# A change to a kernel

A Trainium2 kernel in raw Bass. Each change is traced through the code before it is run; then its result is given, and at the end why.

## The inputs

From the reference program:

~~~python
kernel_name = 'mk_gnn_ffn_d2_gnn_r8_2f459b'
~~~

The reference program's inputs, by name, type and shape:

~~~text
x: float32 [6250, 256]
src: int32 [200000]
dst: int32 [200000]
L0_gnn_W: float32 [256, 256]
L0_gnn_attn_l: float32 [4, 64]
L0_gnn_attn_r: float32 [4, 64]
L0_gnn_bias: float32 [256]
L0_ffn_gate_w: float32 [256, 8]
L0_ffn_gate_b: float32 [8]
L0_ffn_w1: float32 [8, 256, 1024]
L0_ffn_b1: float32 [8, 1024]
L0_ffn_w2: float32 [8, 1024, 256]
L0_ffn_b2: float32 [8, 256]
L1_gnn_W0: float32 [256, 256]
L1_gnn_b0: float32 [256]
L1_gnn_g0: float32 [256]
L1_gnn_bt0: float32 [256]
L1_gnn_W1: float32 [256, 256]
L1_gnn_b1: float32 [256]
L1_gnn_g1: float32 [256]
L1_gnn_bt1: float32 [256]
L1_ffn_Wr: float32 [256, 8]
L1_ffn_br: float32 [8]
L1_ffn_ln_g: float32 [8, 256]
L1_ffn_ln_b: float32 [8, 256]
L1_ffn_W1: float32 [8, 256, 1024]
L1_ffn_b1: float32 [8, 1024]
L1_ffn_W2: float32 [8, 1024, 256]
L1_ffn_b2: float32 [8, 256]
~~~

## The kernel

This version passes the check below. Parts that the changes do not touch are left out, as marked.

~~~python
import math
from contextlib import ExitStack
import numpy as np
import concourse.bass as bass
from concourse import mybir
F32 = mybir.dt.float32
I32 = mybir.dt.int32
BF16 = mybir.dt.bfloat16
F16 = mybir.dt.float16
ALU = mybir.AluOpType
ACT = mybir.ActivationFunctionType
AX_X = mybir.AxisListType.X
RMAX = bass.bass_isa.ReduceOp.max
P = 128
D = 256
# ... lines 16 to 19 left out
TB = 7
# ... lines 21 to 26 left out
EB = 256
# ... lines 28 to 36 left out
assert NKEPT % UN == 0
PCH = math.ceil(PAIRS / P)
PCOL = PCH * P
AW = 264
# ... lines 41 to 57 left out
WIN = 8
KEYS = NT * WIN
# ... lines 60 to 69 left out
BK = math.ceil(BP / P)
BCOL = BK * P
OR = 16
PG = 4
LB = 8
AT = NT * P
assert NVB * VB == NBP * EB and NVB <= P
assert KEYS <= 512 and BP % OR == 0 and UNITS % UR == 0
assert NG * TB == NT
# ... lines 79 to 93 left out
def build(nc, x, src, dst, g0_w, g0_al, g0_ar, g0_bias, f0_gw, f0_gb, f0_w1, f0_b1, f0_w2, f0_b2,
# ... lines 95 to 100 left out
    table0 = nc.dram_tensor("table0", [NT * P, AW], F32).ap()
    counts = nc.dram_tensor("counts", [VT * P, AT], F16).ap()
    x_kept = nc.dram_tensor("x_kept", [NT * P, D], F32).ap()
    edge_rows = nc.dram_tensor("edge_rows", [NKEPT * EB, AW], F32).ap()
# ... lines 105 to 108 left out
    with ExitStack() as ctx:
        ctx.enter_context(nc.allow_non_contiguous_dma(reason="a few short index and bias loads"))
        def sb(name, shape, dt=F32):
            return ctx.enter_context(nc.sbuf_tensor(name, shape, dt))
# ... lines 113 to 120 left out
        psum_all = ctx.enter_context(nc.psum_tensor("banks", [P, 8 * 512], F32))
        psum = [psum_all[:, i * 512:(i + 1) * 512] for i in range(8)]
        xres = sb("xres", [P, NT, D])
        xflat = xres[:, :, :].rearrange("p t d -> p (t d)")
        arena = sb("arena", [P, ARENA])
# ... lines 126 to 129 left out
        acc_flat = room(NT * AW)
# ... lines 131 to 134 left out
        got = room(UN * 2 * AW).rearrange("p (u j n) -> p u j n", u=UN, j=2)
        msg = room(RB * 2 * AW).rearrange("p (u j n) -> p u j n", u=RB, j=2)
        wproj = room(KC * AW).rearrange("p (c n) -> p c n", c=KC)
# ... lines 138 to 153 left out
        assert W2W <= y_at
# ... lines 155 to 160 left out
        a_ring = arena[:, ring_at:ring_at + AT].bitcast(F16).rearrange("p (u a n) -> p u a n", u=2, a=NT)
        wgcn_at = ARENA - KC * D
        assert ring_at + AT <= used[0]
# ... lines 164 to 169 left out
        rings = sb("rings", [P, TB * (D + AW)])
        y_ring = rings[:, 0:TB * D].rearrange("p (t d) -> p t d", t=TB)
        yt_ring = sb("yt_ring", [P, 3, D])
        stage_flat = rings[:, TB * D:]
        stage = stage_flat.rearrange("p (t d) -> p t d", t=TB)
        onehot_t = stage_flat[:, 0:RB * P].bitcast(BF16).rearrange("p (u j n) -> p u j n", u=RB, j=2)
        hmid = rings[:, 0:2 * FF].rearrange("p (s c n) -> p s c n", s=2, c=FC)
        x_in = rings[:, 2 * FF:2 * FF + 2 * D].rearrange("p (s d) -> p s d", s=2)
        y_out = rings[:, 2 * FF + 2 * D:2 * FF + 4 * D].rearrange("p (s d) -> p s d", s=2)
# ... lines 179 to 213 left out
        with nc.Block() as block:
# ... lines 215 to 237 left out
            def _(sp):
# ... lines 239 to 247 left out
                done = 0
                while done < rowsp:
                    n = min(P, rowsp - done)
                    lo = E + 4 * done
# ... lines 252 to 254 left out
                    done += n
# ... lines 256 to 268 left out
        piota = acc_flat[:, base + 8:base + 8 + PCOL]
# ... lines 270 to 280 left out
        trow = acc_flat[0:1, b4 + 2 * PCH * EB:b4 + 2 * PCH * EB + PCOL]
        trow2 = acc_flat[0:1, base + 8 + PCOL:base + 8 + PCOL + PAIRS + 4]
        assert b4 + 2 * PCH * EB + PCOL <= NT * AW
        with nc.Block() as block:
# ... lines 285 to 298 left out
            def _(pool):
# ... lines 300 to 304 left out
                link(pool.iota(piota, pattern=[[1, PCOL]], base=0, channel_multiplier=0,
# ... lines 306 to 316 left out
            def _(dve):
# ... lines 318 to 330 left out
                link(dve.tensor_scalar(ind, piota, pstart, None, ALU.is_ge))
# ... lines 332 to 336 left out
                for h in range(2):
                    link(dve.tensor_copy(trow[:, h * (PCOL // 2):(h + 1) * (PCOL // 2)],
# ... lines 339 to 341 left out
                for group, lo in ((KEPT, 0), (LIVE, NKEPT)):
                    own_ = trow[:, lo:lo + STEPS * len(group)].rearrange("p (s u) -> p u s", u=len(group))
# ... lines 344 to 418 left out
        def project(tag, width, w_sb, rows_of, evac, load, n_load, before=None, n_before=0, store=None):
# ... lines 420 to 440 left out
                @block.scalar
                def _(act):
                    rows = rows_of.get("act")
                    def fill(eng, s, k, u):
                        wait(eng, s["t"], k - TB + 1)
                        rows(eng, s, k, u)
                    def body(i):
                        for u in range(TB):
                            if rows:
                                rows_ahead(act, fill, i, u)
                            if "act" in evac:
                                evac["act"](act, s, i, u)
                    if rows:
                        for u in range(AHEAD):
                            fill(act, s, u, u)
                    groups(act, body)
                @block.vector
                def _(dve):
                    rows = rows_of.get("dve")
                    if before:
                        before(dve, s)
                    def transposed(i, u):
                        k = i * TB + u
                        dve.wait_ge(s["t"], k + 1)
                        wait(dve, s["f"], k - 1)
                        dve.tensor_copy(yt_ring[:, TURN[u], :], psum[TURN[u]][:, 0:D]).then_inc(s["yt"], 1)
                    def body(i):
                        for u in range(TB):
                            if rows:
                                rows_ahead(dve, rows, i, u)
                            transposed(i, u)
                            if "dve" in evac:
                                if u:
                                    evac["dve"](dve, s, i, u - 1)
                                elif not (isinstance(i, int) and i == 0):
                                    evac["dve"](dve, s, i - 1, TB - 1)
                    if rows:
                        for u in range(AHEAD):
                            rows(dve, s, u, u)
                    groups(dve, body)
                    if "dve" in evac:
                        evac["dve"](dve, s, NG - 1, TB - 1)
                @block.tensor
                def _(pe):
                    pe.wait_ge(s["w"], n_load)
                    wait(pe, s["b"], n_before)
                    def turn(i, u):
                        k = i * TB + u
                        pe.wait_ge(s["y"], k + 1)
                        wait(pe, s["yt"], k - 1)
                        for c in range(KC):
                            last = pe.transpose(psum[TURN[u]][:, c * P:(c + 1) * P],
                                                cols(y_ring[:, u, :], c), ident[:, :])
                        last.then_inc(s["t"], 1)
                    def product(i, u):
                        k = i * TB + u
                        pe.wait_ge(s["yt"], k + 1)
                        wait(pe, s["e"], k - 1)
                        for c in range(KC):
                            last = pe.matmul(psum[3 + TURN[u]][:, 0:width], yt_ring[:, TURN[u], c * P:(c + 1) * P],
                                             w_sb[:, c, 0:width], start=(c == 0), stop=(c == KC - 1))
                        last.then_inc(s["f"], 1)
                    def body(i):
                        for u in range(TB):
                            turn(i, u)
                            if u:
                                product(i, u - 1)
                            elif not (isinstance(i, int) and i == 0):
                                product(i - 1, TB - 1)
                    groups(pe, body)
                    product(NG - 1, TB - 1)
        def layernorm_rows(act, s, t, u):
            act.activation(y_ring[:, u, :], xflat[:, bass.ds(t * D, D)], ACT.Identity,
                           bias=own(nmr, t), scale=own(rstd, t)).then_inc(s["y"], 1)
        def attend_and_count():
            at = [0]
            def tmp(width):
                at[0] += width
                return arena[:, at[0] - width:at[0]]
            block16 = tmp(AT).bitcast(F16).rearrange("p (u a n) -> p u a n", u=2, a=NT)
# ... lines 521 to 529 stand in the diff
            vlow, th_t = tmp(VT), tmp(VT)
            wnum, wlow, pstart = tmp(WG), tmp(WG), tmp(WG)
            pcol, wcol, ccol, lowcol, c4 = (tmp(BK) for _ in range(5))
            cidx, c4_i = tmp(BK).bitcast(I32), tmp(BK).bitcast(I32)
            assert at[0] <= NT * AW
            at[0] = NT * AW + 4 * PCOL
            onehot_at = at[0]
            tmp(UN * EB + UN * 2 * AW)
# ... lines 538 to 544 stand in the diff
            at[0] = onehot_at
            last_i, last_f, crow = tmp(NCH)[0:1, :].bitcast(I32), tmp(NCH)[0:1, :], tmp(NCH)[0:1, :]
            below = tmp(NCH)
            srcf, rel = arena[:, 0:BCOL], arena[:, BCOL:2 * BCOL]
            src_i, dst_i = srcf.bitcast(I32), rel.bitcast(I32)
            assert 2 * BCOL <= AT
            bf = arena[:, msg_at:msg_at + BCOL]
            bf_i = bf.bitcast(I32)
            er_at = peak_at - NT * (HEADS + 8)
            assert max(at[0], gat_at) <= er_at
            ptab = arena[0:1, ARENA - BP:].bitcast(I32)
# ... lines 556 to 562 stand in the diff
                return min(P, NW - g * P)
            in_, c_, v_, pe_, g_, t_ = (sem("count_" + n) for n in ("in", "c", "v", "pe", "g", "t"))
            mark = {}
            Q = NCH // 4
            ROWS = [(b, n, min(512, BCOL - 512 * n)) for n, b in enumerate((0, 1, 2, 3, 6))]
            assert ROWS[-1][2] > 0 and 512 * len(ROWS) >= BCOL
            def count_sp(sp):
                    sp.dma_start(last_i.rearrange("a (b c) -> a b c", c=1),
                                 dst_pad.rearrange("(a b c) -> a b c", a=1, c=CH)[:, :, CH - 1:CH]).then_inc(in_, 16)
                    sp.dma_start(th_i[0:NVB, :], dst_pad.rearrange("(k e) -> k e", e=VB)[:, 0:1]).then_inc(in_, 16)
            def count_dve(dve):
                    link = Chain(dve, v_)
                    dve.wait_ge(c_, 7)
                    dve.wait_ge(in_, 32)
                    link(dve.tensor_copy(last_f, last_i))
                    link(dve.tensor_tensor(last_f, last_f, crow, ALU.add))
                    mark["last"] = link.n
                    link(dve.tensor_copy(th[0:NVB, :], th_i[0:NVB, :]))
                    link(dve.tensor_tensor(th[0:NVB, :], th[0:NVB, :], pnum[0:NVB, :], ALU.add))
                    link(dve.tensor_scalar(th_t[0:NVB, :], vlow[0:NVB, :], -1.0, th[0:NVB, :], ALU.mult, ALU.add))
                    link(dve.tensor_tensor(later[0:NVB, :, :],
                                           iota_n[0:NVB, :].unsqueeze(1).broadcast_to([NVB, VT, P]),
                                           th_t[0:NVB, :].unsqueeze(2).broadcast_to([NVB, VT, P]), ALU.is_ge))
                    link(dve.tensor_copy(ones16, ones[:, 0:1]))
                    link(dve.tensor_copy(first16, tile_one[:, :]))
                    link(dve.tensor_copy(ident16[:, :], ident[:, :]))
                    link(dve.tensor_scalar(p1, pnum, 1.0, None, ALU.add))
                    mark["later"] = link.n
                    dve.wait_ge(pe_, 1)
                    for g in range(WG):
                        for h in range(4):
                            link(dve.tensor_scalar(below[:, h * Q:(h + 1) * Q], psum[h][:, 0:Q], wlow[:, g:g + 1], None,
                                                   ALU.is_lt))
                        link(dve.reduce_sum(pstart[:, g:g + 1], below, AX_X))
                    link(dve.tensor_tensor(pstart, pstart, wnum, ALU.add))
                    for g in range(WG):
                        link(dve.tensor_scalar(ind[:, g, :], piota, pstart[:, g:g + 1], None, ALU.is_ge))
                    mark["ind"] = link.n
                    dve.wait_ge(pe_, 2)
                    link(dve.tensor_scalar(real_of[:, 0, :], psum[4][:, 0:VT], -1.0, p1, ALU.mult, ALU.add))
                    link(dve.tensor_scalar(real_of[:, 1, :], real_of[:, 0, :], float(P), None, ALU.add))
                    mark["real"] = link.n
                    dve.wait_ge(pe_, 3)
                    link(dve.tensor_copy(wcol, psum[5][:, 0:BK]))
                    link(dve.tensor_tensor(ccol, pcol, wcol, ALU.subtract))
                    link(dve.tensor_scalar(cidx, ccol, float(NCH - 1), None, ALU.min))
                    mark["cidx"] = link.n
                    link(dve.tensor_scalar(c4_i, cidx, 4, None, ALU.arith_shift_right))
# ... lines 611 to 617 stand in the diff
                        link(dve.tensor_copy(trow[:, 512 * n:512 * n + w], psum[b][0:1, 0:w]))
                    link(dve.tensor_copy(ptab, trow[:, 0:BP]))
                    link(dve.tensor_scalar(ztab, ptab.rearrange("p (g u) -> p u g", u=PG)[:, PG - 1, :],
                                           UW.bit_length() - 1, None, ALU.arith_shift_right))
                    link(dve.tensor_scalar(ztab, ztab, 1, None, ALU.add))
                    link(dve.tensor_scalar(ptab, ptab, 7, 9, ALU.bitwise_and, ALU.logical_shift_left))
                    for g in range(WG):
                        lo = (g * P + UW - 1) // UW
                        n = height(g) // UW
                        first = 1 if g == 0 else 0
                        col = psum[4 if g < 4 else 7][0:1, (g % 4) * P:(g % 4) * P + height(g)]
                        link(dve.tensor_copy(etab[:, lo - 1 + first:lo - 1 + n],
                                             col.rearrange("p (n u) -> p u n", u=UW)[:, 0, first:n]))
                    link(dve.memset(etab[:, UNITS - 1:UNITS], BP))
                    dve.wait_ge(g_, 32 * BK)
                    link(dve.tensor_copy(rel, dst_i))
                    link(dve.tensor_tensor(by_pair(rel), by_pair(rel),
                                           lowcol.unsqueeze(2).broadcast_to([P, BK, CH]), ALU.subtract))
                    link(dve.tensor_scalar(bf_i, src_i, P - 1, None, ALU.bitwise_and))
                    link(dve.tensor_copy(bf, bf_i))
                    link(dve.tensor_scalar(src_i, src_i, ~127, None, ALU.bitwise_and))
                    link(dve.tensor_copy(srcf, src_i))
                    link(dve.scalar_tensor_tensor(out=srcf, in0=srcf, scalar=WIN / P, in1=rel,
                                                  op0=ALU.mult, op1=ALU.add))
                    link(dve.tensor_scalar(bad, rel, float(WIN), None, ALU.is_ge))
                    link(dve.scalar_tensor_tensor(out=bad, in0=rel, scalar=0.0, in1=bad, op0=ALU.is_lt, op1=ALU.add))
                    link(dve.scalar_tensor_tensor(out=srcf, in0=bad, scalar=8192.0, in1=srcf,
                                                  op0=ALU.mult, op1=ALU.add))
                    link(dve.memset(blank, 0.0))
                    mark["cooked"] = link.n
# ... lines 648 to 654 stand in the diff
                        last = pe.matmul(psum[h][:, 0:Q], ones[0:1, :], last_f[:, h * Q:(h + 1) * Q],
                                         start=True, stop=True)
                    last.then_inc(pe_, 1)
                    pe.wait_ge(v_, mark["later"])
                    for t in range(VT):
                        last = pe.matmul(psum[4][:, t:t + 1], later[0:NVB, t, :], ones16[0:NVB, :],
                                         start=True, stop=True)
                    last.then_inc(pe_, 1)
                    pe.wait_ge(v_, mark["ind"])
                    def counted(g):
                        return (ones16 if g else first16)[0:height(g), :]
                    for k in range(BK):
                        for g in range(WG):
                            last = pe.matmul(psum[5][:, k:k + 1], ind[0:height(g), g, k * P:(k + 1) * P], counted(g),
                                             start=(g == 0), stop=(g == WG - 1))
                    last.then_inc(pe_, 1)
                    pe.wait_ge(v_, mark["real"])
                    for b, n, w in ROWS:
                        for g in range(WG):
                            pe.matmul(psum[b][0:1, 0:w], counted(g), ind[0:height(g), g, 512 * n:512 * n + w],
                                      start=(g == 0), stop=(g == WG - 1))
                    for g in range(WG):
                        last = pe.matmul(psum[4 if g < 4 else 7][0:1, (g % 4) * P:(g % 4 + 1) * P], pstart[:, g:g + 1],
                                         ident[:, :], start=True, stop=True)
                    last.then_inc(pe_, 1)
                    pe.wait_ge(v_, mark["cooked"])
                    for n in range(2 * BK):
                        k, a = n // 2, n % 2
                        if n >= 8:
                            pe.wait_ge(t_, n - 7)
                        pe.transpose(psum[n % 8][:, 0:P], by_pair((srcf, bf)[a])[:, k, :],
                                     ident[:, :]).then_inc(pe_, 1)
            def count_rows(pool):
                    link = Chain(pool, c_)
                    def count(out, pattern, step):
                        link(pool.iota(out, pattern=pattern, base=0, channel_multiplier=step,
                                       allow_small_or_imprecise_dtypes=True))
                    count(crow, [[1, NVB], [0, VB // CH]], 0)
                    count(pnum, [[0, 1]], 1)
                    count(vlow, [[P, VT]], 0)
                    count(wnum, [[P, WG]], 1)
                    count(wlow, [[WIN * P, WG]], WIN)
                    count(pcol, [[P, BK]], 1)
                    count(piota, [[1, BCOL]], 0)
            def fetch_pairs(pool):
                    pool.wait_ge(pe_, 4)
                    pool.wait_ge(v_, mark["cidx"])
                    for k in range(BK):
                        for a, table in ((src_i, src_pad), (dst_i, dst_pad)):
                            pool.indirect_dma_start(out=by_pair(a)[:, k, :], out_offset=None,
                                                    in_=table.rearrange("(b e) -> b e", e=CH),
                                                    in_offset=bass.IndirectOffsetOnAxis(ap=cidx[:, k:k + 1], axis=0)
                                                    ).then_inc(g_, 16)
            hot, done, copied, zeroed = (sem("fill_" + n) for n in ("hot", "done", "copied", "zeroed"))
            clear = sem("clear")
            stored = [sem(f"fill_stored{u}") for u in range(2)]
            by_bank = psum_all[:, :].rearrange("p (b n) -> p b n", b=8)
            def unit(u):
                r = u % UR
                return by_bank[:, UW * r:UW * (r + 1), 0:KEYS]
            def load_many(eng, table, lo, n, low, high, why=None):
                return nc.values_load_multi_w_load_instructions(
                    table[0:1, lo:lo + n], engines=(eng,), min_val=low, max_val=high,
                    skip_runtime_bounds_check_because=why)[1]
# ... lines 719 to 734 stand in the diff
            def fill_pe(pe):
                    pe.wait_ge(v_, mark["cooked"])
                    for p in range(BP):
                        if p % 16 == 0:
                            at_ = load_many(mybir.EngineType.PE, ptab, p, 16, 0, 7 * 512,
                                            "masked to 7 << 9 when the table was made")
                            need = load_many(mybir.EngineType.PE, ztab, p // PG, 16 // PG, 1, UNITS)
# ... lines 742 to 748 stand in the diff
                        act.wait_ge(copied, UNITS_PER_TILE * (t + 1))
                        act.dma_start(counts[t * P:(t + 1) * P, :],
                                      block16[:, t % 2, :, :].rearrange("p a n -> p (a n)")).then_inc(stored[t % 2], 16)
                    act.wait_ge(v_, mark["cooked"])
                    for u in range(UR):
                        act.wait_ge(t_, 2 * BK)
                        act.copy(unit(u), blank.unsqueeze(1).broadcast_to([P, UW, KEYS])).then_inc(zeroed, 1)
                    for u in range(UNITS):
                        t, j = divmod(u, UNITS_PER_TILE)
                        if j == 0:
                            ends = load_many(mybir.EngineType.Activation, etab, u, UNITS_PER_TILE, 1, BP)
                            if t >= 2:
                                act.wait_ge(stored[t % 2], 16 * (t // 2))
                        act.wait_ge(done, ends[j])
                        act.copy(block16[:, t % 2, :, j * UW * WIN:(j + 1) * UW * WIN].rearrange(
                                     "p a (b v) -> p b a v", b=UW),
                                 unit(u).rearrange("p b (a v) -> p b a v", v=WIN)).then_inc(copied, 1)
                        if u + UR < UNITS:
                            act.wait_ge(copied, u + 1)
                            act.copy(unit(u), blank.unsqueeze(1).broadcast_to([P, UW, KEYS])).then_inc(zeroed, 1)
                        if j == 0 and t:
                            store(t - 1)
                    store(VT - 1)
                    for u in range(2):
                        act.wait_ge(stored[u], 16 * (VT // 2))
                    act.copy(acc_flat[:, 0:AT], blank[:, 0:1].broadcast_to([P, AT])).then_inc(clear, 1)
            tag, gw, mw = "gat_walk", AW, MW
            s_oh, s_t, s_ht, s_b, s_z, s_w, s_m, s_a, s_acc, s_c, s_one = (
                sem(tag + "_" + n) for n in ("oh", "t", "ht", "b", "z", "w", "m", "a", "acc", "c", "one"))
            s_g = [sem(f"{tag}_g{u}") for u in range(UN)]
            s_ld = [sem(f"{tag}_ld{u}") for u in range(UN)]
            s_st = [sem(f"{tag}_st{u}") for u in range(UN)]
            KROUNDS = NKEPT // UN
            zt = small[:, :].rearrange("p (u j h) -> p u j h", u=RB, j=2)
            banks_t = [psum[u % 2][:, 0:EB] for u in range(UN)]
            banks_e = [psum[2 + u % 2][:, 0:16].rearrange("p (j h) -> p j h", j=2) for u in range(UN)]
            banks_a = [psum[4 + u % RB] for u in range(UN)]
            def final(i):
                return isinstance(i, int) and i == STEPS - 1
            def steps(eng, body):
                body(0)
                with eng.Fori(1, STEPS - 1) as i:
                    body(i)
                body(STEPS - 1)
            def tiles_of(eng, i, kind, table):
                words = nc.values_load_multi_w_load_instructions(
                    table[0:1, bass.ds(i * (UN // 4), UN // 4)], engines=(kind,), min_val=0, max_val=(1 << 24) - 1,
                    skip_runtime_bounds_check_because="four tile numbers, each a count of at most NT - 1, in six bits each")[1]
                return lambda u: eng.snap((words[u // 4] // (1 << (6 * (u % 4)))) % 64)
            def fetch(pool, u, pair):
                    for j in range(2):
                        pool.indirect_dma_start(out=got[:, u, j, :], out_offset=None, in_=table0,
                                                in_offset=bass.IndirectOffsetOnAxis(
                                                    ap=src_sb[:, 2 * pair + j:2 * pair + j + 1], axis=0)
                                                ).then_inc(s_g[u], 16)
            def fetch_edges(pool):
                    for n in range(NKEPT):
                        i, u = divmod(n, UN)
                        wait(pool, s_st[u], 16 * i)
                        fetch(pool, u, n)
                    for i in range(STEPS):
                        for u in LIVE:
                            if i:
                                pool.wait_ge(s_m, UN * (i - 1) + u + 1)
                            else:
                                pool.wait_ge(s_st[u], 16 * KROUNDS)
                            fetch(pool, u, pair_of(i, u))
            def keep_sp(sp):
                    for n in range(NKEPT):
                        i, u = divmod(n, UN)
                        sp.wait_ge(s_g[u], 32 * (i + 1))
                        sp.dma_start(edge_rows[n * EB:(n + 1) * EB, :].rearrange("(j p) d -> p j d", p=P),
                                     got[:, u, :, :]).then_inc(s_st[u], 16)
                    for u in range(UN):
                        sp.wait_ge(s_st[u], 16 * KROUNDS)
            def walk_sp(sp):
                    def load(i, u):
                        wait(sp, s_m, UN * (i - 1) + u + 1)
                        sp.dma_start(got[:, u, :, :], edge_rows[bass.ds(pair_of(i, u) * EB, EB), :].rearrange(
                            "(j p) d -> p j d", p=P)).then_inc(s_ld[u], 16)
# ... lines 829 to 846 left out
            def walk_dve(dve):
                    def make_onehot(i, u):
                        c = 2 * pair_of(i, u)
                        dve.tensor_tensor(onehot[:, u, :, :], iota_n[:, :].unsqueeze(1).broadcast_to([P, 2, P]),
                                          dst_sb[:, bass.ds(c, 2)].unsqueeze(2).broadcast_to([P, 2, P]),
                                          ALU.is_equal).then_inc(s_oh, 1)
                    def score_sum(i, u):
# ... lines 854 to 859 left out
                        dve.tensor_tensor(zt[:, u % RB, :, :], got[:, u, :, D:AW], banks_e[u], ALU.add).then_inc(s_c, 1)
# ... lines 861 to 868 left out
                    def messages(i, u, j):
                        if j == 0:
                            dve.wait_ge(s_w, UN * i + u + 1)
                        done = dve.tensor_tensor(
                            msg[:, u % RB, j, 0:D].rearrange("p (h d) -> p h d", h=HEADS),
                            got[:, u, j, 0:D].rearrange("p (h d) -> p h d", h=HEADS),
                            msg[:, u % RB, j, D:GW].unsqueeze(2).broadcast_to([P, HEADS, HD]), ALU.mult)
                        if j == 1:
                            done.then_inc(s_m, 1)
                    def collect(i, u, t):
# ... lines 879 to 881 left out
                        cell = arena[:, bass.ds(t * AW, mw)]
                        dve.tensor_tensor(cell, cell, banks_a[u][:, 0:mw], ALU.add).then_inc(s_acc, 1)
                    dve.memset(msg[:, :, :, GW:AW], 1.0).then_inc(s_one, 1)
# ... lines 885 to 979 left out
        def dense_walk(tag, bias):
# ... lines 981 to 991 left out
            with nc.Block() as block:
# ... lines 993 to 1041 left out
                def _(dve):
                    flat = real_of[:, :, :].rearrange("p k t -> p (k t)")
                    def choose(r, u):
                        wait(dve, o_r, r - 1)
                        dve.tensor_scalar(pick[:, u, 0, :], iota_n[:, :], flat[:, bass.ds(r, 1)], None, ALU.is_equal)
                        dve.tensor_scalar(pick[:, u, 1, :], iota_n[:, :], flat[:, bass.ds(r + VT + 1, 1)], None,
                                          ALU.is_equal).then_inc(o_c, 1)
# ... lines 1049 to 1066 left out
        def own_peaks():
# ... lines 1068 to 1070 left out
            hot, low = onehot[:, 0, :, :], onehot[:, 1, :, :]
# ... lines 1072 to 1075 left out
            with nc.Block() as block:
# ... lines 1077 to 1082 left out
                def _(pool):
                    with pool.If(is_wide(pool)):
                        with pool.Fori(0, PAIRS) as n:
                            pool.wait_ge(f_v, ops * n + 2)
                            pool.sem_inc(f_go, 1)
                            for j in range(2):
                                pool.indirect_dma_start(out=got[:, 0, j, 0:AW], out_offset=None, in_=table0,
# ... lines 1090 to 1092 left out
                def _(dve):
                    def pair(n, own_, t):
                        at = [1]
                        def link(ins):
                            ins.then_inc(f_v, 1)
                            at[0] += 1
                            dve.wait_ge(f_v, ops * n + at[0])
                        link(dve.tensor_copy(idx_ring[:, 0:2], src_sb[:, bass.ds(2 * own_, 2)]))
                        link(dve.tensor_tensor(hot, iota_n[:, :].unsqueeze(1).broadcast_to([P, 2, P]),
                                               dst_sb[:, bass.ds(2 * own_, 2)].unsqueeze(2).broadcast_to([P, 2, P]),
                                               ALU.is_equal))
                        link(dve.tensor_scalar(low, hot, FMAX, -FMAX, ALU.mult, ALU.add))
                        dve.wait_ge(f_g, 32 * n + 32)
                        for j in range(2):
                            for h in range(HEADS):
                                link(dve.scalar_tensor_tensor(
                                    out=masked[:, j, h, :], in0=hot[:, j, :],
# ... lines 1110 to 1153 left out
        def gat_out_act(act, s, i, u):
# ... lines 1155 to 1157 left out
            act.copy(er_flat[:, bass.ds(k * 8, HEADS)], psum[3 + TURN[u]][:, GW:AW])
            act.copy(stage[:, u, 0:GW], psum[3 + TURN[u]][:, 0:GW]).then_inc(s["e"], 1)
        def gat_out_dve(dve, s, i, u):
# ... lines 1161 to 1165 left out
            dve.tensor_scalar(stage[:, u, GW:AW], stage[:, u, D:GW], 0.2, None, ALU.mult).then_inc(s["q"], 1)
# ... lines 1167 to 1175 left out
        project("gat", AW, wproj, {"act": gat_rows},
# ... lines 1177 to 1179 left out
        with nc.Block() as block:
# ... lines 1181 to 1186 left out
            def _(dve):
# ... lines 1188 to 1196 left out
                link(dve.tensor_copy(peak, small[:, 8:12].unsqueeze(1).broadcast_to([P, NT, HEADS])))
# ... lines 1198 to 1219 left out
        with nc.Block() as block:
# ... lines 1221 to 1227 left out
            def _(dve):
# ... lines 1229 to 1242 left out
                for g in range(NG):
# ... lines 1244 to 1246 left out
                    link(dve.tensor_tensor(ah, ah, acc[:, t0:t1, D:GW].unsqueeze(3).broadcast_to([P, TB, HEADS, HD]),
                                           ALU.mult))
                    link(dve.tensor_tensor(a, a, bias_bc.unsqueeze(1).broadcast_to([P, TB, D]), ALU.add))
# ... lines 1250 to 1273 left out
        def route(tag, choices, cap):
# ... lines 1275 to 1277 left out
            def tmp(width):
                at[0] += width
                return arena[:, at[0] - width:at[0]]
            def grid():
                return tmp(W).rearrange("p (t e) -> p t e", e=NE)
            probs, hit, chosen, tot, incl, place, within, t0 = (grid() for _ in range(8))
            oh = [grid() for _ in range(choices)]
            top = [tmp(NT) for _ in range(choices)]
            red, red2, m = tmp(NT), tmp(NT), tmp(NT)
            num, tiles_of_e, ends, start, rowbase, iota_m = (tmp(NE) for _ in range(6))
            num_i = tmp(NE).bitcast(I32)
            te = tmp(P)
            def over_e(a):
                return a.unsqueeze(2).broadcast_to([P, NT, NE])
            def over_t(a):
                return a.unsqueeze(1).broadcast_to([P, NT, NE])
            with nc.Block() as block:
# ... lines 1295 to 1305 left out
                def _(dve):
# ... lines 1307 to 1314 left out
                    for k in range(choices):
                        link(dve.tensor_reduce(top[k], probs, AX_X, ALU.max))
                        link(dve.tensor_tensor(hit, probs, over_e(top[k]), ALU.is_equal))
                        link(dve.tensor_tensor(hit, hit, over_t(iota_m), ALU.mult))
                        link(dve.tensor_reduce(red, hit, AX_X, ALU.min))
                        link(dve.tensor_tensor(oh[k], over_t(iota_m), over_e(red), ALU.is_equal))
# ... lines 1321 to 1558 left out
        def combine(tag, choices, tiles, write_out):
            s_v, s_done, s_out, s_k = (sem(tag + "_" + n) for n in ("v", "done", "out", "k"))
            s_g = [sem(f"{tag}_g{u}") for u in range(TB)]
            picks = [pick_a, pick_b][:choices]
            with nc.Block() as block:
# ... lines 1564 to 1580 left out
                def _(dve):
                    if choices == 1:
# ... lines 1583 to 1587 left out
                        for g in range(NG):
# ... lines 1589 to 1591 left out
                            link(dve.copy_predicated(y, mask, zero.broadcast_to([P, TB * D])))
# ... lines 1593 to 1647 left out
        def batch_stats(tag, g, bt, add_to_x):
# ... lines 1649 to 1663 left out
            with nc.Block() as block:
# ... lines 1665 to 1673 left out
                def _(dve):
                    dve.wait_ge(s_in, 32)
                    if add_to_x:
                        for g_ in range(NG):
                            xs = x_back[:, g_ * TB:(g_ + 1) * TB, :]
                            dve.wait_ge(s_back, 16 * NG)
                            dve.tensor_tensor(xs, xs, bn_b.unsqueeze(1).broadcast_to([P, TB, D]),
# ... lines 1681 to 1684 left out
                    with dve.Fori(0, NG) as i:
                        a = group(i)
                        dve.tensor_tensor(a, a, mu.unsqueeze(1).broadcast_to([P, TB, D]), ALU.subtract).then_inc(s_c, 1)
# ... lines 1688 to 1692 left out
                    if add_to_x:
                        dve.wait_ge(s_x, NG)
                        for g_ in range(NG):
                            a = xres[:, g_ * TB:(g_ + 1) * TB, :]
                            xs = x_back[:, g_ * TB:(g_ + 1) * TB, :]
                            link(dve.tensor_tensor(a, a, bn_g.unsqueeze(1).broadcast_to([P, TB, D]), ALU.mult))
# ... lines 1699 to 1756 left out
~~~

## The check

Each version is built for the chip and then run in the instruction-level simulator with its race detector on. The run must end, and the outputs must be finite and agree with the reference within bounds. A version can fail by a data race, a semaphore race, a deadlock, NaN or inf, wrong values, a read of memory that it has not written, or a refusal by the build. The simulator fills memory that was never written with NaN and refuses most reads of bytes that still belong to an earlier tile.

## Change 1, to the kernel above

~~~diff
--- before.py
+++ after.py
@@ -521,9 +521,9 @@
             lanes16 = tmp(P * LB // 2).bitcast(F16).rearrange("p (n u) -> p n u", u=LB)
             bcols16 = tmp(BCOL // 2).bitcast(F16)
             both = tmp(VT * P // 2)
-            kcols = both[:, 0:BCOL]
+            kcols16 = both[:, 0:BCOL // 2].bitcast(F16)
             later = both.bitcast(BF16)[:, 0:VT * P].rearrange("p (t n) -> p t n", t=VT)
-            trow = kcols[0:1, :]
+            trow = both[0:1, 0:BCOL]
             ztab, etab = (tmp(n)[0:1, :].bitcast(I32) for n in (BP // PG, UNITS))
             ones16, first16 = tmp(1).bitcast(BF16)[:, 0:1], tmp(1).bitcast(BF16)[:, 0:1]
             pnum, p1, th, th_i = tmp(1), tmp(1), tmp(1), tmp(1).bitcast(I32)
@@ -538,7 +538,7 @@
             msg_at = at[0]
             oh_b = onehot.rearrange("p u j n -> p (u j n)")[:, 0:OR * P // 2].bitcast(BF16).rearrange(
                 "p (w n u) -> p w n u", w=OR // LB, u=LB)
-            oh_k = tmp(OR * KEYS // 2).bitcast(BF16).rearrange("p (u n) -> p u n", u=OR)
+            oh_k = tmp(OR * KEYS // 2).bitcast(BF16).rearrange("p (w n u) -> p w n u", w=OR // PG, u=PG)
             gat_at = at[0]
             at[0] = onehot_at
             ind = tmp(WG * BCOL // 2).bitcast(BF16).rearrange("p (g n) -> p g n", g=WG)
@@ -556,7 +556,9 @@
             assert ARENA - BP >= used[0] - 2 * D
             piota, bad = rings[:, 0:BCOL], rings[:, 0:BCOL]
             blank = rings[:, BCOL:BCOL + KEYS // 2].bitcast(BF16)
-            keys16 = rings[:, BCOL + KEYS // 2:BCOL + KEYS].bitcast(F16)
+            keys16 = rings[:, BCOL + KEYS // 2:BCOL + KEYS // 2 + PG * KEYS // 2].bitcast(F16).rearrange(
+                "p (n u) -> p n u", u=PG)
+            assert BCOL + (PG + 1) * KEYS // 2 <= TB * (D + AW)
             def by_pair(a):
                 return a.rearrange("p (k e) -> p k e", k=BK)
             def height(g):
@@ -611,7 +613,7 @@
                     link(dve.tensor_copy(c4, c4_i))
                     link(dve.scalar_tensor_tensor(out=lowcol, in0=wcol, scalar=float(WIN), in1=c4,
                                                   op0=ALU.mult, op1=ALU.subtract))
-                    link(dve.tensor_copy(keys16, piota[:, 0:KEYS]))
+                    link(dve.tensor_copy(keys16, piota[:, 0:KEYS].unsqueeze(2).broadcast_to([P, KEYS, PG])))
                     link(dve.tensor_copy(lanes16, iota_n[:, :].unsqueeze(2).broadcast_to([P, P, LB])))
                     dve.wait_ge(pe_, 4)
                     for b, n, w in ROWS:
@@ -648,7 +650,8 @@
                     for n in range(2 * BK):
                         k, a = n // 2, n % 2
                         dve.wait_ge(pe_, 5 + n)
-                        dve.tensor_copy((kcols, bcols16)[a][:, k * P:(k + 1) * P], psum[n % 8][:, 0:P]).then_inc(t_, 1)
+                        dve.tensor_scalar((kcols16, bcols16)[a][:, k * P:(k + 1) * P], psum[n % 8][:, 0:P], 16384.0, None,
+                                          ALU.min).then_inc(t_, 1)
             def count_pe(pe):
                     pe.wait_ge(v_, mark["last"])
                     for h in range(4):
@@ -719,16 +722,15 @@
             def fill_dve(dve):
                     dve.wait_ge(t_, 2 * BK)
                     for p in range(BP):
-                        if p % PG == 0 and p >= OR:
-                            dve.wait_ge(done, p - OR + PG)
                         if p % LB == 0:
                             if p >= OR:
                                 dve.wait_ge(done, p - OR + LB)
                             dve.tensor_tensor(oh_b[:, p // LB % (OR // LB), :, :], lanes16,
                                               bcols16[:, p:p + LB].unsqueeze(1).broadcast_to([P, P, LB]), ALU.is_equal)
-                        last = dve.tensor_scalar(oh_k[:, p % OR, :], keys16, kcols[:, p:p + 1], None, ALU.is_equal)
-                        if p % PG == PG - 1:
-                            last.then_inc(hot, 1)
+                        if p % PG == 0:
+                            dve.tensor_tensor(oh_k[:, p // PG % (OR // PG), :, :], keys16,
+                                              kcols16[:, p:p + PG].unsqueeze(1).broadcast_to([P, KEYS, PG]),
+                                              ALU.is_equal).then_inc(hot, 1)
                     dve.wait_ge(done, BP)
                     dve.wait_ge(copied, UNITS)
                     dve.memset(acc_flat[:, AT:], 0.0).then_inc(clear, 1)
@@ -742,7 +744,8 @@
                         if p % PG == 0:
                             pe.wait_ge(zeroed, need[p % 16 // PG])
                             pe.wait_ge(hot, p // PG + 1)
-                        pe.matmul(psum_all[:, bass.ds(at_[p % 16], KEYS)], oh_b[:, p // LB % (OR // LB), :, p % LB], oh_k[:, p % OR, :],
+                        pe.matmul(psum_all[:, bass.ds(at_[p % 16], KEYS)], oh_b[:, p // LB % (OR // LB), :, p % LB],
+                                  oh_k[:, p // PG % (OR // PG), :, p % PG],
                                   start=False, stop=False, skip_group_check=True).then_inc(done, 1)
             def fill_act(act):
                     def store(t):
~~~

### Trace

1. The diff, hunk by hunk.
- Hunk 1: `kcols` (fp32, BCOL words) becomes `kcols16` (F16, BCOL//2 words) at the start of `both`. `trow` is now `both[0:1, 0:BCOL]`.
- Hunk 2: `oh_k` keeps its size; its view becomes (w n u) with w=OR//PG=4 and u=PG=4.
- Hunk 3: `keys16` grows from KEYS//2 to PG*KEYS//2 words of `rings`, as [P, KEYS, PG]; one assert is new.
- Hunk 4: the copy into `keys16` reads a broadcast of `piota`.
- Hunk 5: the evacuation of the transposes (8 banks, semaphore `t_`) becomes a `tensor_scalar` with min 16384.
- Hunk 6: `fill_dve` drops its wait on `done` at each PG. One `tensor_tensor` replaces four `tensor_scalar`, and increments `hot`.
- Hunk 7: the matmul's moving operand becomes `oh_k[:, p // PG % (OR // PG), :, p % PG]`.

2. Does the `both` layout still hold? `trow` covers the same bytes as before. `kcols16` covers words 0 to BCOL/2 and holds BCOL halves, so `kcols16[:, k*P:(k+1)*P]` reaches its end exactly at k=BK-1. It overwrites `trow` on partition 0. The users of `trow` are the copies into it and the copy to `ptab` on DVE, each through `link`, whose Chain carries a count; `mark["cooked"]` comes after them. PE waits for `mark["cooked"]` before its first transpose, and DVE waits `pe_ >= 5 + n` before the first write of `kcols16`. `later` also lies there; PE's reads of it end with the second `pe_` increment, and DVE waited `pe_ >= 2` long before. Those bytes are free.

3. Where does the new `keys16` reach? It starts at BCOL + KEYS/2 and ends at BCOL + 5*KEYS/2. `rings` has TB*(D+AW) = 7*520 = 3640 words. `blank` ends at BCOL + KEYS/2, so the two touch without overlap; `piota` and `bad` end at BCOL.
The assert needs BCOL + 2.5*KEYS <= 3640. ROWS has five entries with a positive last width, so BCOL lies in 2176 to 2560. KEYS <= 512 and NT is a multiple of 7, so KEYS is at most 504. With 504 the keys and blank need 1260, leaving 2380 for BCOL: 2176 and 2304 fit, 2432 does not. The constants are left out, so the total cannot be formed. The build stops here if BCOL is 2432 or more at KEYS=504; this stays an open risk.

4. Does anything else use those ring words meanwhile? Printed aliases are `y_ring`, `stage_flat`, `stage`, `onehot_t`, `hmid`, `x_in` and `y_out`. The projection's ring work belongs to an earlier block, and `piota` already reached past word 1792 into its stage. `onehot_t` starts at word 1792 and may overlap `keys16`; it holds transposed one-hots of the walk. The walk's one-hot input is made on DVE by `make_onehot`, into `onehot`, whose bytes `oh_b` uses until `done` reaches BP. If the walk follows `fill_dve`, DVE's last `keys16` read precedes any `onehot_t` write. The block that joins them is left out, but `fill_dve` has `dve.wait_ge(done, BP)` after its loop, which fits that order.

5. Is `keys16` filled correctly? Source is `piota[:, 0:KEYS].unsqueeze(2)`, broadcast to [P, KEYS, 4]; value n sits at (n, u) for each u. `piota` has BCOL >= KEYS columns, was waited through `dve.wait_ge(c_, 7)`, and is overwritten only by `bad` later in the chain. Keys up to 503 or 511 are exact in F16.

6. Can F16 make a false match in `kcols16`? A good value is (src & ~127)*8/128 + rel, an integer below KEYS, so exact. A bad value has 8192 added. Large pads would overflow F16, but the min acts first in fp32 and gives 16384, which is finite and no key. Integers to 2048 are exact, and larger ones round to at least 2048, so no bad value becomes a key by rounding. One that was a key before would already have matched in fp32. rel goes no lower than about -8100, well inside F16. For `bcols16` the values are 0 to 127 and the min changes nothing.

7. Is the evacuation legal? DVE reads one fp32 PSUM operand, takes an immediate and writes F16 into SBUF. The narrow-write rule concerns PSUM outputs only. Bank reuse is still guarded: PE waits `t_ >= n - 7` at n >= 8 and the instruction still increments `t_` once, 2*BK in total.

8. Does the removed wait leave a slot open? OR=16, LB=8, PG=4.
- p=0, 4, 8, 12: slots 0 to 3, first use, no wait needed.
- p=16: wait `done >= 8`; slot 0 held pairs 0..3, closed. p=20: no wait of its own; slot 1 held pairs 4..7, and 8 completions cover them.
- p=24: wait `done >= 16`; slots 2 and 3 (p=28) held pairs 8..15.
- Last group, p=BP-4: the wait at BP-8 was for `done >= BP-16`; the slot's old pairs are BP-20..BP-17, all below that.
The trimmed wait was p-12, and the stronger p-8 at each multiple of eight subsumes both of its occurrences. The Trainium skill's tensor engine page says matmuls complete in program order, so `done` counts pairs in order.

9. Do `hot` and its waits agree? DVE increments once per four pairs: 1 after p=0, 5 after p=16, BP/4 at the end. PE waits `p // PG + 1`: 1 at p=0, 5 at p=16. `oh_b` is written just before `oh_k` at p%8=0 and has no increment; its completion is carried by the following instruction's, as DVE is a strict FIFO queue. Formerly four instructions stood between instead of none, but the carrying semaphore was already that of a later DVE instruction, so no write is signalled earlier than its own successor.

10. Could it deadlock? At p=16 DVE needs 8 completions; PE needs `hot` 1 and 2, both given by p=4, and `zeroed` from ACT, which depends on `copied` and `done` only. DVE never waits for more than formerly.

11. Operands of the new compare: `keys16` [P, KEYS, 4], `kcols16[:, p:p+4]` broadcast to [P, KEYS, 4], output `oh_k[:, w, :, :]` [P, KEYS, 4]. Both inputs are in SBUF and start at partition 0. `kcols16` was awaited by `t_ >= 2 * BK`. The output element (n, u) is one when key n equals column p+u. PE reads u = p%4 of slot w = p//4%4: for p=21, w=1, u=1, written at p=20 from column 21. Step is 8 bytes along the partition, legal for a moving operand, both operands bf16. While DVE fills another w, the ranges are disjoint.

12. Weighing. Values, slots, semaphore counts and shapes close. The riskiest new access is the write of `oh_k` at p=20 without its own wait, closed by `dve.wait_ge(done, p - OR + LB)` at p=16. What remains is the new assert over `rings` and the unseen walk joining. The forecast is a pass.

Verdict before the run: it passes the check (chance of passing: 90 in 100).

### Result

The version passed the check. It also gave the right result on a Trainium2 chip.

## Why change 1 passed

A near version produced NaN or inf:

~~~text
NonfiniteError: arena has 50176 nonfinite elements, 25%
~~~

From that version to this one:

~~~diff
--- before.py
+++ after.py
@@ -651,5 +651,6 @@
                         k, a = n // 2, n % 2
                         dve.wait_ge(pe_, 5 + n)
-                        dve.tensor_copy((kcols16, bcols16)[a][:, k * P:(k + 1) * P], psum[n % 8][:, 0:P]).then_inc(t_, 1)
+                        dve.tensor_scalar((kcols16, bcols16)[a][:, k * P:(k + 1) * P], psum[n % 8][:, 0:P], 16384.0, None,
+                                          ALU.min).then_inc(t_, 1)
             def count_pe(pe):
                     pe.wait_ge(v_, mark["last"])
~~~

The change narrows the keys from fp32 `kcols` to F16 `kcols16`, whose largest finite value is 65504. The cooked value is `srcf` plus 8192 for each pair entry marked `bad`, and `rel` for an entry far outside its window can be large. In fp32 that was harmless. The line that keeps it right is the `tensor_scalar` with `16384.0` and `ALU.min`: it clamps in fp32 before the narrow write, and 16384 is finite and equals no key.

The near version differs only there. It used `tensor_copy`, and `arena has 50176 nonfinite elements, 25%` followed. 50176 is 128 × 392, and 25% of 128 × 392 × 4. That is likely the broadcast operand `kcols16[:, p:p + PG]` of shape [P, KEYS, PG] with KEYS = 392, where a quarter of the elements are infinite. The message does not name the instruction. The F16 limit is a fact of the format. The rule that refuses such an operand comes from the message. An infinite key would also match nothing in `is_equal`, so harm on a chip from the near version is doubtful (not run).

The dropped wait is safe because `dve.wait_ge(done, p - OR + LB)` at p=16 asks for 8, which covers the old waits for 4 and 8.

The trace in hindsight. Step 6 decided it: "Large pads would overflow F16, but the min acts first in fp32". The near version's message bears this out.

Step 9 is false in "Formerly four instructions stood between instead of none": after the `oh_b` write came four `oh_k` writes, and the fourth carried `hot`, so three stood between. The conclusion is unaffected.

Step 10 is false in "which depends on `copied` and `done` only": `fill_act` also waits on `v_` for `mark["cooked"]`, on `t_` for 2 * BK and on `stored` before some of its `zeroed` increments. None of these waits needs a later step of `fill_dve`, and the change alters none of them, so there is still no deadlock.

Step 3 left the `rings` assert open. The build passed, so it holds. If the message's 392 is KEYS, as is likely, the need is BCOL + 980 against 3640, met by every BCOL up to 2560.

Step 4 rested on left-out lines for the walk's use of `onehot_t`; the passing run settles that doubt. Step 6's "about -8100" also rests on constants left out.

To carry over. When an intermediate that carries sentinel or out-of-window values is narrowed from fp32 to F16, bound its largest value and check that a clamp acts in fp32 before the narrow write, to a finite value that equals no key.
